# A change to a kernel

A Trainium2 kernel in raw Bass. Each change is traced through the code before it is run; then its result is given, and at the end why.

## The inputs

From the reference program:

~~~python
kernel_name = 'mk_dlrm_tower_d1_rec_r8_4e8bcf'
~~~

The reference program's inputs, by name, type and shape:

~~~text
r_gnn_feature: float32 [512, 128]
ids: int32 [512, 33]
tbl_0: float32 [1250, 128]
tbl_1: float32 [12500, 128]
tbl_2: float32 [1000, 128]
tbl_3: float32 [12500, 128]
tbl_4: float32 [1000, 128]
tbl_5: float32 [12500, 128]
tbl_6: float32 [1000, 128]
tbl_7: float32 [12500, 128]
tbl_8: float32 [125000, 128]
tbl_9: float32 [12500, 128]
tbl_10: float32 [1250, 128]
tbl_11: float32 [1000, 128]
tbl_12: float32 [1000, 128]
tbl_13: float32 [12500, 128]
tbl_14: float32 [1250, 128]
tbl_15: float32 [12500, 128]
tbl_16: float32 [1000, 128]
tbl_17: float32 [1250, 128]
tbl_18: float32 [12500, 128]
tbl_19: float32 [1250, 128]
tbl_20: float32 [1000, 128]
tbl_21: float32 [1000, 128]
tbl_22: float32 [1000, 128]
tbl_23: float32 [1000, 128]
tbl_24: float32 [1250, 128]
tbl_25: float32 [1250, 128]
tbl_26: float32 [1250, 128]
tbl_27: float32 [1250, 128]
tbl_28: float32 [1000, 128]
tbl_29: float32 [1250, 128]
tbl_30: float32 [1000, 128]
tbl_31: float32 [1250, 128]
tbl_32: float32 [1000, 128]
W_top1: float32 [384, 512]
b_top1: float32 [512]
W_top2: float32 [512, 256]
b_top2: float32 [256]
W_top3: float32 [256, 1]
L0_rec_attn_W: float32 [128, 128]
L0_rec_attn_b: float32 [128]
~~~

## The kernel

This version passes the check below. Parts that the changes do not touch are left out, as marked.

~~~python
from contextlib import ExitStack
import numpy as np
import concourse.bass as bass
from concourse import mybir
BATCH = 512
FIELDS = 33
DIM = 128
TILE = 128
TILES = BATCH // TILE
SHIFTS = FIELDS // 2
PAIRS = SHIFTS * FIELDS
WIDE = FIELDS + SHIFTS
QUAD = 4
QUADS = TILE // QUAD
BODIES = QUADS // 2
DIRECT = 6
SPLIT = SHIFTS - DIRECT
DCOLS = DIRECT * FIELDS
SCOLS = SPLIT * FIELDS
HALF = PAIRS // 2
BANK = 512
GROUPS = 8
YPAIRS = 8
YCOLS = 2 * FIELDS
TPAIRS = TILE // 4
EARLY = BATCH - TILE
SQUARE = FIELDS * FIELDS
FIRST_SIDE = 5
LAST_SIDE = FIRST_SIDE + GROUPS
XFIELDS = 4
PRO = 10
SIDE = 2 * GROUPS + 2
HID1 = 512
HID2 = 256
def field_attention_tower(nc, gnn, ids, tables, w1, b1, w2, b2, w3, attn_w, attn_b, out):
    f32 = mybir.dt.float32
    f32r = mybir.dt.float32r
    ALU = mybir.AluOpType
    ACT = mybir.ActivationFunctionType
    AX = mybir.AxisListType.X
    AP = bass.AP
    rows_dram = nc.dram_tensor("rows_scratch", (TILES, TILE, FIELDS * DIM), f32)
    square_dram = nc.dram_tensor("square_scratch", (TILES, TILE, SQUARE), f32)
    with ExitStack() as ctx:
        def sb(name, shape, dt=f32):
            return ctx.enter_context(nc.sbuf_tensor(name, shape, dt))
        def sem(name):
            return ctx.enter_context(nc.semaphore(name))
        ids_sb = sb("ids_sb", [128, TILES, FIELDS], mybir.dt.int32)
        rows = sb("rows", [128, FIELDS, DIM])
        stage = sb("stage", [128, XFIELDS * DIM])
        emb = [sb(f"emb{i}", [128, TILE * WIDE]) for i in range(3)]
        prod_d = sb("prod_d", [128, 2, QUAD * DCOLS])
        prod_s = sb("prod_s", [128, 2, QUAD * SCOLS])
# ... lines 55 to 58 left out
        gT = sb("gT", [128, BATCH])
# ... lines 60 to 71 left out
        inv_total = sb("inv_total", [128, 1])
        square = sb("square", [128, WIDE * FIELDS])
        folded = expd
        yrows = sb("yrows", [2 * FIELDS, YPAIRS, DIM])
        ymat = sb("ymat", [2 * FIELDS, YPAIRS, YCOLS])
        ytmp = sb("ytmp", [128, 2, YPAIRS * FIELDS])
        z_raw = sb("z_raw", [128, BATCH])
        w3_sb = sb("w3_sb", [128, 2])
        b1_sb = sb("b1_sb", [128, 4])
        b2_sb = sb("b2_sb", [128, 2])
        tail_rows = [v[0:2 * FIELDS, 0:TPAIRS * DIM].rearrange("p (m d) -> p m d", d=DIM)
                     for v in (rows[:, :, :].rearrange("p f d -> p (f d)"), emb[1])]
        tail_mat = emb[2][0:2 * FIELDS, 0:2 * TPAIRS * YCOLS].rearrange("p (m i) -> p m i", i=YCOLS)
        zT = emb[1][:, TPAIRS * DIM:TPAIRS * DIM + BATCH]
        w1_sb = diag[0][:, 0:3 * HID1].rearrange("p (c n) -> p c n", c=3)
        w2_sb = diag[0][:, 3 * HID1:3 * HID1 + 4 * HID2].rearrange("p (c n) -> p c n", c=4)
        h1 = fm[:, :, :].rearrange("p a n -> p (a n)")[:, 0:4 * BATCH]
        h2 = fm[:, :, :].rearrange("p a n -> p (a n)")[:, 4 * BATCH:6 * BATCH]
        y_sb = ytmp[0:1, :, :].rearrange("p h n -> p (h n)")[:, 0:BATCH]
        ps = ctx.enter_context(nc.psum_tensor("ps", [128, 4, BANK], f32))
        ps_sc = ctx.enter_context(nc.psum_tensor("ps_sc", [128, 2, BANK], f32))
        ps_y = ctx.enter_context(nc.psum_tensor("ps_y", [128, 2, BANK], f32))
# ... lines 94 to 119 left out
        s_band = sem("s_band")
# ... lines 121 to 123 left out
        s_ylo = sem("s_ylo")
        s_y = sem("s_y")
        s_ymul = sem("s_ymul")
        s_z = sem("s_z")
        s_tail_rows = sem("s_tail_rows")
        s_tail_zero = sem("s_tail_zero")
        s_tail_mat = sem("s_tail_mat")
        s_tail_y = sem("s_tail_y")
        s_tail_ymul = sem("s_tail_ymul")
        s_tail_z = sem("s_tail_z")
        s_mlp = sem("s_mlp")
        s_mlpact = sem("s_mlpact")
        s_out = sem("s_out")
        def segments():
            for t in range(TILES):
                for k, n in ((0, 1), (1, 1), (2, 1), (3, 1), (4, 1), (FIRST_SIDE, 1), (FIRST_SIDE + 1, 1), (FIRST_SIDE + 2, GROUPS - 2),
                             (LAST_SIDE, 1), (LAST_SIDE + 1, 1), (LAST_SIDE + 2, 1)):
                    yield t, k, n
        def run(eng, body):
            for t, k, n in segments():
                if n == 1:
                    body(t, k, k)
                else:
                    with eng.Fori(0, n) as i:
                        body(t, k + i, k)
        def wait(eng, s, v):
            if not isinstance(v, int) or v > 0:
                eng.wait_ge(s, v)
        def side_x(t, k0):
            return t < TILES - 1 and FIRST_SIDE <= k0 <= LAST_SIDE
        def side_y(t, k0):
            return t > 0 and FIRST_SIDE <= k0 < LAST_SIDE
        def store_square(eng, t, stored):
            dst = square_dram[t]
            eng.dma_start(dst[:, 0:SHIFTS * FIELDS], folded[:, :]).then_inc(stored, 16)
            eng.dma_start(dst[:, SHIFTS * FIELDS:SQUARE], square[:, SHIFTS * FIELDS:SQUARE]).then_inc(stored, 16)
        block = ctx.enter_context(nc.Block())
        @block.sync
        def _(sp):
# ... lines 163 to 170 left out
            def pick_load(t, k, q):
                sp.wait_ge(s_diag, t + 1)
                wait(sp, s_scores, 2 * (BODIES * t + k) + q - 1)
                sp.dma_start(pick[:, q, :], diag[t % 2][:, bass.ds((2 * k + q) * 128, 128)]).then_inc(s_pick[q], 16)
            def side_loads(t, g):
                wait(sp, s_y, 2 * (GROUPS * t + g))
                for r in range(2):
                    lane = slice(FIELDS * r, FIELDS * (r + 1))
                    src = AP(tensor=rows_dram, offset=t * TILE * FIELDS * DIM + (16 * g + r) * FIELDS * DIM,
                             ap=[[DIM, FIELDS], [2 * FIELDS * DIM, YPAIRS], [1, DIM]])
                    sp.dma_start(yrows[lane, :, :], src).then_inc(s_ylo, 16)
                    src = AP(tensor=square_dram, offset=t * TILE * SQUARE + (16 * g + r) * SQUARE,
                             ap=[[FIELDS, FIELDS], [2 * SQUARE, YPAIRS], [1, FIELDS]])
                    sp.dma_start(ymat[lane, :, lane], src).then_inc(s_ylo, 16)
            def body(t, k, k0):
                pick_load(t, k, 0)
                pick_load(t, k, 1)
                if FIRST_SIDE - 1 <= k0 < LAST_SIDE and t < TILES - 1:
                    if k0 == FIRST_SIDE - 1:
                        sp.wait_ge(s_gather, 16 * FIELDS * (t + 1))
                    sp.wait_ge(s_xpose, PRO + SIDE * t + 2 * (k - FIRST_SIDE + 1))
                    if k0 == LAST_SIDE - 1:
                        sp.dma_start(stage[:, 0:DIM], rows[:, FIELDS - 1, :]).then_inc(s_stage, 16)
                    else:
                        sp.dma_start(stage[:, :], rows[:, bass.ds(XFIELDS * (k - FIRST_SIDE + 1), XFIELDS), :]
                                     .rearrange("p f d -> p (f d)")).then_inc(s_stage, 16)
                if FIRST_SIDE - 1 <= k0 < LAST_SIDE - 1 and t > 0:
                    if k0 == FIRST_SIDE - 1:
                        sp.wait_ge(s_rows_out, 16 * t)
                        sp.wait_ge(s_square_out, 32 * t)
                    side_loads(t - 1, k - FIRST_SIDE + 1)
            for t in range(TILES):
                for k in range(FIRST_SIDE):
                    body(t, k, k)
                if t == TILES - 1:
                    sp.wait_ge(s_rows_out, 16 * TILES)
                    sp.wait_ge(s_stage, 16 * (GROUPS + 1) * (TILES - 1))
                    sp.wait_ge(s_z, 2 * GROUPS * (TILES - 2))
                    for h in range(2):
                        for r in range(2):
                            src = AP(tensor=rows_dram, offset=(t * TILE + 2 * TPAIRS * h + r) * FIELDS * DIM,
                                     ap=[[DIM, FIELDS], [2 * FIELDS * DIM, TPAIRS], [1, DIM]])
                            sp.dma_start(tail_rows[h][FIELDS * r:FIELDS * (r + 1), :, :], src).then_inc(s_tail_rows, 16)
                    for q in range(2):
                        sp.wait_ge(s_pick[q], 16 * BODIES * t)
                    sp.dma_start(w1_sb, w1.rearrange("(c p) n -> p c n", p=128)).then_inc(s_mlpload, 16)
                    sp.dma_start(w2_sb, w2.rearrange("(c p) n -> p c n", p=128)).then_inc(s_mlpload, 16)
                with sp.Fori(FIRST_SIDE, LAST_SIDE - 1) as k:
                    body(t, k, FIRST_SIDE)
                for k in range(LAST_SIDE - 1, BODIES):
                    body(t, k, k)
            t = TILES - 1
            sp.wait_ge(s_square, TILES)
            store_square(sp, t, s_square_last)
            sp.wait_ge(s_square_last, 32)
            sp.wait_ge(s_tail_zero, 1)
            for r in range(2):
                lane = slice(FIELDS * r, FIELDS * (r + 1))
                src = AP(tensor=square_dram, offset=(t * TILE + r) * SQUARE,
                         ap=[[FIELDS, FIELDS], [2 * SQUARE, 2 * TPAIRS], [1, FIELDS]])
                sp.dma_start(tail_mat[lane, :, lane], src).then_inc(s_tail_mat, 16)
            sp.wait_ge(s_mlpact, 16)
            sp.dma_start(out.rearrange("b o -> o b"), y_sb).then_inc(s_out, 16)
            sp.wait_ge(s_out, 16)
        @block.gpsimd
        def _(pool):
            pool.memset(ident[:, :], 0.0).then_inc(s_ident, 1)
            pool.wait_ge(s_ident, 1)
            pool.affine_select(out=ident[:, :], in_=ident[:, :], compare_op=ALU.not_equal, fill=1.0,
                               base=0, pattern=[[-1, 128]], channel_multiplier=1).then_inc(s_ident, 1)
            def gather(t, f):
                return pool.indirect_dma_start(
                    out=rows[:, f, :], out_offset=None, in_=tables[f],
                    in_offset=bass.IndirectOffsetOnAxis(ap=ids_sb[:, t, f:f + 1], axis=0))
            pool.wait_ge(s_ids, 16)
            for f in range(FIELDS):
                gather(0, f).then_inc(s_field[f // XFIELDS], 16)
            for i, s in enumerate(s_field):
                pool.wait_ge(s, 16 * min(XFIELDS, FIELDS - XFIELDS * i))
            pool.dma_start(rows_dram[0], rows[:, :, :].rearrange("p f d -> p (f d)")).then_inc(s_rows_out, 16)
            for t in range(1, TILES):
                pool.wait_ge(s_rows_out, 16 * t)
                if t == 1:
                    pool.wait_ge(s_xpose, PRO)
                else:
                    pool.wait_ge(s_stage, 16 * (GROUPS + 1) * (t - 1))
                for f in range(FIELDS):
                    gather(t, f).then_inc(s_gather, 16)
                pool.wait_ge(s_gather, 16 * FIELDS * t)
                pool.dma_start(rows_dram[t], rows[:, :, :].rearrange("p f d -> p (f d)")).then_inc(s_rows_out, 16)
                if t >= 2:
                    pool.wait_ge(s_square, t - 1)
                    store_square(pool, t - 2, s_square_out)
            pool.wait_ge(s_square, TILES - 1)
            store_square(pool, TILES - 2, s_square_out)
            pool.wait_ge(s_z, 2 * GROUPS * (TILES - 1))
            pool.memset(tail_mat, 0.0).then_inc(s_tail_zero, 1)
        @block.vector
        def _(dve):
            nc.vector.memset(diag[0][:, :], 0.0).then_inc(s_zero, 1)
            nc.vector.memset(diag[1][:, :], 0.0).then_inc(s_zero, 1)
            nc.vector.memset(square[:, :], 0.0).then_inc(s_zero, 1)
            nc.vector.memset(ymat[:, :, :], 0.0).then_inc(s_zero, 1)
            dve.wait_ge(s_split_w, 2)
            nc.vector.tensor_tensor(w_lo[:, :], wT[:, :], w_hi[:, :], ALU.subtract).then_inc(s_split_w, 1)
            def products(dst, t, k, q, first, count):
                e, row = emb[t % 3], TILE * WIDE
                at = (2 * k + q) * WIDE
                a = AP(tensor=e, offset=at, ap=[[row, 128], [32 * WIDE, QUAD], [0, count], [1, FIELDS]])
                b = AP(tensor=e, offset=at + first, ap=[[row, 128], [32 * WIDE, QUAD], [1, count], [1, FIELDS]])
                o = dst.rearrange("p (g s i) -> p g s i", g=QUAD, i=FIELDS)
                return nc.vector.tensor_tensor(o, a, b, ALU.mult)
            def low_half(n, q):
                wait(dve, s_prod_s, n + 1)
                wait(dve, s_high, 2 * (n + 1))
                wait(dve, s_main, 3 * (n - 1))
                nc.vector.tensor_tensor(low[:, q, :], prod_s[:, q, :], high[:, q, :],
                                        ALU.subtract).then_inc(s_low, 1)
            def y_half(t, g, h):
                at = 2 * (GROUPS * t + g) + h
                dve.wait_ge(s_y, at + 1)
                wait(dve, s_z, at - 1)
                e = AP(tensor=emb[t % 3], offset=(16 * g + 8 * h) * WIDE,
                       ap=[[TILE * WIDE, 128], [WIDE, 8], [1, FIELDS]])
                nc.vector.tensor_tensor(ytmp[:, h, :].rearrange("p (b i) -> p b i", i=FIELDS), e,
                                        ps_y[:, h, 0:8 * FIELDS].rearrange("p (b i) -> p b i", i=FIELDS),
                                        ALU.mult).then_inc(s_ymul, 1)
                dve.wait_ge(s_ymul, at + 1)
                nc.vector.tensor_reduce(z_raw[:, bass.ds(TILE * t + 16 * g + 8 * h, 8)],
                                        ytmp[:, h, :].rearrange("p (b i) -> p b i", i=FIELDS),
                                        axis=AX, op=ALU.add).then_inc(s_z, 1)
            def softmax_max(t):
                dve.wait_ge(s_sc_out, t + 1)
                nc.vector.tensor_reduce(neg_max[:, :], scores[:, :], axis=AX, op=ALU.max,
                                        negate=True).then_inc(s_max, 1)
            def softmax_scale(t):
                dve.wait_ge(s_exp, t + 1)
                nc.vector.reciprocal(inv_total[:, :], total[:, :]).then_inc(s_inv, 1)
                dve.wait_ge(s_inv, t + 1)
                wait(dve, s_square_out, 32 * t)
                band = AP(tensor=square, offset=FIELDS,
                          ap=[[WIDE * FIELDS, 128], [FIELDS, SHIFTS], [FIELDS + 1, FIELDS]])
                nc.vector.tensor_scalar(band, expd[:, :].rearrange("p (s i) -> p s i", i=FIELDS),
                                        inv_total[:, 0:1], None, ALU.mult).then_inc(s_band, 1)
                dve.wait_ge(s_band, t + 1)
                nc.vector.tensor_tensor(folded[:, :], square[:, 0:SHIFTS * FIELDS],
                                        square[:, SQUARE:SQUARE + SHIFTS * FIELDS], ALU.add).then_inc(s_square, 1)
            def body(t, k, k0):
                if k0 == 0:
                    dve.wait_ge(s_emb, t + 1)
                    if t == 0:
                        dve.wait_ge(s_copied, PRO)
                if t > 0 and k0 == 2:
                    softmax_max(t - 1)
                if t > 0 and k0 == 3:
                    softmax_scale(t - 1)
                for q in range(2):
                    n = 2 * (BODIES * t + k) + q
                    if t == 0 and k0 == 0 and q == 0:
                        products(prod_d[:, q, :], t, k, q, 1, DIRECT).then_inc(s_prod_d, 1)
                    wait(dve, s_low, n - 1)
                    products(prod_s[:, q, :], t, k, q, DIRECT + 1, SPLIT).then_inc(s_prod_s, 1)
                    if t > 0 or k0 > 0 or q > 0:
                        low_half(n - 1, 1 - q)
                        wait(dve, s_main, 3 * (n - 2) + 1)
                        products(prod_d[:, q, :], t, k, q, 1, DIRECT).then_inc(s_prod_d, 1)
                    if t > 0 and FIRST_SIDE < k0 <= LAST_SIDE:
                        y_half(t - 1, k - FIRST_SIDE - 1, q)
            dve.wait_ge(s_zero, 4)
            run(dve, body)
            low_half(2 * BODIES * TILES - 1, 1)
            softmax_max(TILES - 1)
            softmax_scale(TILES - 1)
            for g in range(GROUPS):
                bank = (ps_y, ps_sc)[g % 2]
                dve.wait_ge(s_tail_y, g + 1)
                wait(dve, s_z, 2 * GROUPS * (TILES - 1))
                e = AP(tensor=emb[(TILES - 1) % 3], offset=16 * g * WIDE,
                       ap=[[TILE * WIDE, 128], [8 * WIDE, 2], [WIDE, 8], [1, FIELDS]])
                wait(dve, s_tail_z, g)
                nc.vector.tensor_tensor(ytmp[:, :, :].rearrange("p h (b i) -> p h b i", i=FIELDS), e,
                                        bank[:, :, 0:8 * FIELDS].rearrange("p h (b i) -> p h b i", i=FIELDS),
                                        ALU.mult).then_inc(s_tail_ymul, 1)
                dve.wait_ge(s_tail_ymul, g + 1)
                nc.vector.tensor_reduce(z_raw[:, EARLY + 16 * g:EARLY + 16 * (g + 1)],
                                        ytmp[:, :, :].rearrange("p h (b i) -> p (h b) i", i=FIELDS),
                                        axis=AX, op=ALU.add).then_inc(s_tail_z, 1)
        @block.scalar
        def _(act):
            def emb_copy(e, f, n, src):
                dst = AP(tensor=e, offset=f, ap=[[TILE * WIDE, 128], [1, n], [WIDE, TILE]])
                return nc.scalar.activation(dst, src, ACT.Copy)
            def emb_repeat(t, copied):
                act.wait_ge(s_copied, copied)
                v = emb[t % 3][:, :].rearrange("p (b f) -> p b f", f=WIDE)
                nc.scalar.activation(v[:, :, FIELDS:WIDE], v[:, :, 0:SHIFTS], ACT.Copy).then_inc(s_emb, 1)
            def make_diag(t, copied):
                act.wait_ge(s_copied, copied)
                if t >= 2:
                    for q in range(2):
# ... lines 371 to 408 left out
            def scores_out(t):
                act.wait_ge(s_scores, QUADS * (t + 1))
                wait(act, s_exp, t)
                nc.scalar.activation(scores[:, :].rearrange("p (c n) -> p c n", c=2), ps_sc[:, :, 0:HALF],
                                     ACT.Copy).then_inc(s_sc_out, 1)
            def exponentials(t):
                act.wait_ge(s_max, t + 1)
                wait(act, s_square_out, 32 * t)
                nc.scalar.activation(expd[:, :], scores[:, :], ACT.Exp, bias=neg_max[:, 0:1],
                                     accum_out=total[:, 0:1]).then_inc(s_exp, 1)
# ... lines 419 to 440 left out
            def body(t, k, k0, dt, dk, dk0):
                for q in range(2):
                    if dt >= 0:
                        drain_start(dt, dk, q)
                    if q == 0 and t > 0 and k0 == 1:
                        scores_out(t - 1)
                    high_half(2 * (BODIES * t + k) + q, q, 0)
                    if dt >= 0:
                        drain_end(dt, dk, dk0, q)
                    high_half(2 * (BODIES * t + k) + q, q, 1)
                if t > 0 and k0 == 2:
                    exponentials(t - 1)
# ... lines 453 to 460 left out
                drain_end(TILES - 1, BODIES - 1, BODIES - 1, q)
            scores_out(TILES - 1)
            act.wait_ge(s_mlpload, 80)
            act.wait_ge(s_z, 2 * GROUPS * (TILES - 1))
            nc.scalar.activation(zT[:, 0:EARLY], z_raw[:, 0:EARLY], ACT.Copy, scale=100.0).then_inc(s_mlpact, 1)
            exponentials(TILES - 1)
            def hidden1(c0, n, done, bank):
                for m in range(4):
                    act.wait_ge(s_mlp, done + m + 1)
                    nc.scalar.activation(h1[:, m * BATCH + c0:m * BATCH + c0 + n], bank(m), ACT.Relu,
                                         bias=b1_sb[:, m:m + 1]).then_inc(s_mlpact, 1)
            def hidden2(c0, n, done, bank):
                for m in range(2):
                    act.wait_ge(s_mlp, done + m + 1)
                    nc.scalar.activation(h2[:, m * BATCH + c0:m * BATCH + c0 + n], bank(m), ACT.Relu,
                                         bias=b2_sb[:, m:m + 1]).then_inc(s_mlpact, 1)
            hidden1(0, EARLY, 0, lambda m: ps[:, m, 0:EARLY])
            hidden2(0, EARLY, 4, lambda m: ps[:, m, 0:EARLY])
            act.wait_ge(s_mlp, 7)
            act.wait_ge(s_tail_z, GROUPS)
            nc.scalar.activation(zT[:, EARLY:BATCH], z_raw[:, EARLY:BATCH], ACT.Copy, scale=100.0).then_inc(s_mlpact, 1)
            nc.scalar.activation(y_sb[:, 0:EARLY], ps[0:1, 2, 0:EARLY], ACT.Copy).then_inc(s_mlpact, 1)
            act.wait_ge(s_mlp, 11)
            hidden1(EARLY, TILE, 7, lambda m: ps[:, 3, m * TILE:(m + 1) * TILE])
            act.wait_ge(s_mlp, 13)
            hidden2(EARLY, TILE, 11, lambda m: ps[:, 0, m * TILE:(m + 1) * TILE])
            act.wait_ge(s_mlp, 14)
            nc.scalar.activation(y_sb[:, EARLY:BATCH], ps[0:1, 1, 0:TILE], ACT.Copy).then_inc(s_mlpact, 1)
        @block.tensor
        def _(pe):
            pe.wait_ge(s_ident, 2)
            pe.wait_ge(s_wload, 48)
            nc.tensor.transpose(ps[:, 0, 0:128], wn[:, :], ident[:, :])
            nc.tensor.transpose(ps[:, 0, 128:256], gnn_sb[:, 0, :], ident[:, :]).then_inc(s_xpose, 1)
            for v in range(1, PRO):
                f, n = XFIELDS * (v - 1), min(XFIELDS, FIELDS - XFIELDS * (v - 1))
# ... lines 497 to 504 left out
            def multiply(t, k, k0, q, steps):
                n = 2 * (BODIES * t + k) + q
                for j in steps:
                    m = 3 * n + j
                    slot = (3 * q + j) % 2
                    if j == 0:
                        pe.wait_ge(s_prod_d, n + 1)
                    if j == 1:
                        pe.wait_ge(s_low, n + 1)
                    if j < 2 and t == 0 and k0 == 0 and q == 0:
                        pe.wait_ge(s_copied, PRO)
                    elif j < 2 or not side_x(t, k0):
                        wait(pe, s_relu, m - 1)
                    if j == 1 and t < TILES - 1 and FIRST_SIDE <= k0 <= LAST_SIDE + 1 and (q == 0 or k0 <= LAST_SIDE):
                        pe.wait_ge(s_copied, PRO + SIDE * t + 2 * (k - FIRST_SIDE) + q)
                    if j == 0:
                        for c in range(2):
                            last = nc.tensor.matmul(ps[:, 2 * slot + c, 0:2 * DCOLS], wT[:, :],
                                                    prod_d[:, q, c * 2 * DCOLS:(c + 1) * 2 * DCOLS],
                                                    start=True, stop=True)
                    else:
                        for a, (w, p) in enumerate(((w_hi, high), (w_hi, low), (w_lo, high))):
                            for c in range(2):
                                g = 2 * (j - 1) + c
                                last = nc.tensor.matmul(ps[:, 2 * slot + c, 0:SCOLS], w[:, :],
                                                        p[:, q, g * SCOLS:(g + 1) * SCOLS],
                                                        start=(a == 0), stop=(a == 2))
                    last.then_inc(s_main, 1)
            def transposes(t, k, k0, q):
                slot = q % 2
                pe.wait_ge(s_relu, 3 * (2 * (BODIES * t + k) + q) + 1)
                if q == 0:
                    pe.wait_ge(s_stage, 16 * ((GROUPS + 1) * t + k - FIRST_SIDE + 1))
                if k0 < LAST_SIDE:
                    for c in range(2):
                        last = nc.tensor.transpose(ps[:, 2 * slot + c, SCOLS:SCOLS + TILE],
                                                   stage[:, (2 * q + c) * DIM:(2 * q + c + 1) * DIM], ident[:, :])
                elif q == 0:
                    last = nc.tensor.transpose(ps[:, 2 * slot, SCOLS:SCOLS + TILE], stage[:, 0:DIM], ident[:, :])
                else:
                    last = nc.tensor.transpose(ps[:, 2 * slot, SCOLS:SCOLS + TILE], gnn_sb[:, t + 1, :], ident[:, :])
                last.then_inc(s_xpose, 1)
            def score(n, q, first, last_quad):
                pe.wait_ge(s_relu, 3 * n + 3)
                for c in range(2):
                    for g in range(QUAD):
                        last = nc.tensor.matmul(ps_sc[32 * g:32 * g + 32, c, 0:HALF],
                                                pick[:, q, 32 * g:32 * g + 32],
                                                fm[:, q, g * PAIRS + c * HALF:g * PAIRS + (c + 1) * HALF],
                                                start=first, stop=last_quad)
                last.then_inc(s_scores, 1)
            def y_multiply(t, g, h):
                at = 2 * (GROUPS * t + g) + h
                if h == 0:
                    pe.wait_ge(s_ylo, 64 * (GROUPS * t + g + 1))
                wait(pe, s_ymul, at - 1)
                for m in range(YPAIRS // 2):
                    last = nc.tensor.matmul(ps_y[:, h, m * YCOLS:(m + 1) * YCOLS], yrows[:, YPAIRS // 2 * h + m, :],
                                            ymat[:, YPAIRS // 2 * h + m, :], start=True, stop=True)
                last.then_inc(s_y, 1)
            def body(t, k, k0):
                for q in range(2):
                    n = 2 * (BODIES * t + k) + q
                    multiply(t, k, k0, q, (0, 1))
                    if t > 0 or k0 > 0 or q > 0:
                        pe.wait_ge(s_pick[1 - q], 16 * (BODIES * t + k + q))
                        first = k0 == 0 and q == 1
                        if first and t > 0:
                            pe.wait_ge(s_sc_out, t)
                        score(n - 1, 1 - q, first, k0 == 0 and q == 0)
                    if side_x(t, k0):
                        transposes(t, k, k0, q)
                    multiply(t, k, k0, q, (2,))
                    if side_y(t, k0):
                        y_multiply(t - 1, k - FIRST_SIDE, q)
            run(pe, body)
            pe.wait_ge(s_pick[1], 16 * BODIES * TILES)
            score(2 * BODIES * TILES - 1, 1, False, True)
            def layer1(c0, n, bank):
                for m in range(4):
                    for c, rhs in enumerate((gT, zT, gT)):
                        last = nc.tensor.matmul(bank(m), w1_sb[:, c, m * 128:(m + 1) * 128], rhs[:, c0:c0 + n],
                                                start=(c == 0), stop=(c == 2))
                    last.then_inc(s_mlp, 1)
            def layer2(m, c0, n, bank):
                for c in range(4):
                    last = nc.tensor.matmul(bank(m), w2_sb[:, c, m * 128:(m + 1) * 128],
                                            h1[:, c * BATCH + c0:c * BATCH + c0 + n], start=(c == 0), stop=(c == 3))
                last.then_inc(s_mlp, 1)
            def layer3(c0, n, bank):
                for c in range(2):
                    last = nc.tensor.matmul(bank, w3_sb[:, c:c + 1], h2[:, c * BATCH + c0:c * BATCH + c0 + n],
                                            start=(c == 0), stop=(c == 1))
                last.then_inc(s_mlp, 1)
            pe.wait_ge(s_mlpload, 80)
            pe.wait_ge(s_mlpact, 1)
            pe.wait_ge(s_relu, 3 * QUADS * TILES)
            layer1(0, EARLY, lambda m: ps[:, m, 0:EARLY])
            pe.wait_ge(s_tail_rows, 64)
            pe.wait_ge(s_tail_mat, 32)
            pe.wait_ge(s_sc_out, TILES)
            for g in range(GROUPS):
                bank = (ps_y, ps_sc)[g % 2]
                wait(pe, s_tail_ymul, g - 1)
                for m in range(YPAIRS):
                    at = YPAIRS * g + m
                    c, h = m % (YPAIRS // 2), m // (YPAIRS // 2)
                    last = nc.tensor.matmul(bank[:, h, c * YCOLS:(c + 1) * YCOLS],
                                            tail_rows[at // TPAIRS][:, at % TPAIRS, :], tail_mat[:, at, :],
                                            start=True, stop=True)
                last.then_inc(s_tail_y, 1)
                if g in (2, 4):
                    pe.wait_ge(s_mlpact, 5)
                    layer2((g - 2) // 2, 0, EARLY, lambda m: ps[:, m, 0:EARLY])
            pe.wait_ge(s_mlpact, 7)
            layer3(0, EARLY, ps[0:1, 2, 0:EARLY])
            pe.wait_ge(s_mlpact, 8)
            layer1(EARLY, TILE, lambda m: ps[:, 3, m * TILE:(m + 1) * TILE])
            pe.wait_ge(s_mlpact, 13)
            for m in range(2):
                layer2(m, EARLY, TILE, lambda m: ps[:, 0, m * TILE:(m + 1) * TILE])
            pe.wait_ge(s_mlpact, 15)
            layer3(EARLY, TILE, ps[0:1, 1, 0:TILE])
def kernel(**inputs):
    import numpy as _np
    import concourse.bacc as _bacc
    from concourse import mybir as _mybir
    from concourse.bass_utils import run_bass_kernel_spmd as _run
    nc = _bacc.Bacc("TRN2", target_bir_lowering=False, num_devices=1)
    arrays, aps = {}, {}
    for name, value in inputs.items():
        a = _np.ascontiguousarray(value)
        arrays[f"in_{name}_dram"] = a
        aps[name] = nc.dram_tensor(f"in_{name}_dram", a.shape, _mybir.dt.from_np(a.dtype), kind="ExternalInput").ap()
    out = nc.dram_tensor("out_0_dram", (BATCH, 1), _mybir.dt.float32, kind="ExternalOutput").ap()
    field_attention_tower(nc, aps["r_gnn_feature"], aps["ids"], [aps[f"tbl_{f}"] for f in range(FIELDS)],
                          aps["W_top1"], aps["b_top1"], aps["W_top2"], aps["b_top2"], aps["W_top3"],
                          aps["L0_rec_attn_W"], aps["L0_rec_attn_b"], out)
    r = _run(nc, [arrays], core_ids=[0])
    return r.results[0]["out_0_dram"]
~~~

## The check

Each version is built for the chip and then run in the instruction-level simulator with its race detector on. The run must end, and the outputs must be finite and agree with the reference within bounds. A version can fail by a data race, a semaphore race, a deadlock, NaN or inf, wrong values, a read of memory that it has not written, or a refusal by the build. The simulator fills memory that was never written with NaN and refuses most reads of bytes that still belong to an earlier tile.

## Change 1, to the kernel above

~~~diff
--- before.py
+++ after.py
@@ -19,10 +19,16 @@
 SCOLS = SPLIT * FIELDS
 HALF = PAIRS // 2
 BANK = 512
-GROUPS = 8
-YPAIRS = 8
-YCOLS = 2 * FIELDS
-TPAIRS = TILE // 4
+STACK = 3
+YTRIPLES = 3
+YROWS = STACK * YTRIPLES
+YCOLS = STACK * FIELDS
+YSHARES = -(-TILE // YROWS)
+YREST = TILE - (YSHARES - 1) * YROWS
+GROUPS = (YSHARES + 1) // 2
+YLOADS = (GROUPS - 1) * 2 * STACK + 2 * YREST
+TSTACKS = -(-TILE // STACK)
+TGROUP = 8
 EARLY = BATCH - TILE
 SQUARE = FIELDS * FIELDS
 FIRST_SIDE = 5
@@ -72,17 +78,16 @@
         inv_total = sb("inv_total", [128, 1])
         square = sb("square", [128, WIDE * FIELDS])
         folded = expd
-        yrows = sb("yrows", [2 * FIELDS, YPAIRS, DIM])
-        ymat = sb("ymat", [2 * FIELDS, YPAIRS, YCOLS])
-        ytmp = sb("ytmp", [128, 2, YPAIRS * FIELDS])
-        z_raw = sb("z_raw", [128, BATCH])
+        yrows = sb("yrows", [YCOLS, 2 * YTRIPLES, DIM])
+        ymat = sb("ymat", [YCOLS, 2 * YTRIPLES, YCOLS])
+        ytmp = sb("ytmp", [128, 2, YROWS * FIELDS])
+        zT = sb("zT", [128, BATCH])
         w3_sb = sb("w3_sb", [128, 2])
         b1_sb = sb("b1_sb", [128, 4])
         b2_sb = sb("b2_sb", [128, 2])
-        tail_rows = [v[0:2 * FIELDS, 0:TPAIRS * DIM].rearrange("p (m d) -> p m d", d=DIM)
-                     for v in (rows[:, :, :].rearrange("p f d -> p (f d)"), emb[1])]
-        tail_mat = emb[2][0:2 * FIELDS, 0:2 * TPAIRS * YCOLS].rearrange("p (m i) -> p m i", i=YCOLS)
-        zT = emb[1][:, TPAIRS * DIM:TPAIRS * DIM + BATCH]
+        tail_rows = emb[1][0:YCOLS, 0:TSTACKS * DIM].rearrange("p (m d) -> p m d", d=DIM)
+        tail_mat = emb[2][0:YCOLS, 0:TSTACKS * YCOLS].rearrange("p (m i) -> p m i", i=YCOLS)
+        tail_tmp = prod_s[:, 0, 0:TGROUP * YCOLS]
         w1_sb = diag[0][:, 0:3 * HID1].rearrange("p (c n) -> p c n", c=3)
         w2_sb = diag[0][:, 3 * HID1:3 * HID1 + 4 * HID2].rearrange("p (c n) -> p c n", c=4)
         h1 = fm[:, :, :].rearrange("p a n -> p (a n)")[:, 0:4 * BATCH]
@@ -173,15 +178,18 @@
                 wait(sp, s_scores, 2 * (BODIES * t + k) + q - 1)
                 sp.dma_start(pick[:, q, :], diag[t % 2][:, bass.ds((2 * k + q) * 128, 128)]).then_inc(s_pick[q], 16)
             def side_loads(t, g):
-                wait(sp, s_y, 2 * (GROUPS * t + g))
-                for r in range(2):
+                wait(sp, s_y, YSHARES * t + 2 * g)
+                last = isinstance(g, int) and g == GROUPS - 1
+                n = 1 if last else 2 * YTRIPLES
+                for r in range(YREST if last else STACK):
+                    row = t * TILE + 2 * YROWS * g + r
                     lane = slice(FIELDS * r, FIELDS * (r + 1))
-                    src = AP(tensor=rows_dram, offset=t * TILE * FIELDS * DIM + (16 * g + r) * FIELDS * DIM,
-                             ap=[[DIM, FIELDS], [2 * FIELDS * DIM, YPAIRS], [1, DIM]])
-                    sp.dma_start(yrows[lane, :, :], src).then_inc(s_ylo, 16)
-                    src = AP(tensor=square_dram, offset=t * TILE * SQUARE + (16 * g + r) * SQUARE,
-                             ap=[[FIELDS, FIELDS], [2 * SQUARE, YPAIRS], [1, FIELDS]])
-                    sp.dma_start(ymat[lane, :, lane], src).then_inc(s_ylo, 16)
+                    src = AP(tensor=rows_dram, offset=row * (FIELDS * DIM),
+                             ap=[[DIM, FIELDS], [STACK * FIELDS * DIM, n], [1, DIM]])
+                    sp.dma_start(yrows[lane, 0:n, :], src).then_inc(s_ylo, 16)
+                    src = AP(tensor=square_dram, offset=row * SQUARE,
+                             ap=[[FIELDS, FIELDS], [STACK * SQUARE, n], [1, FIELDS]])
+                    sp.dma_start(ymat[lane, 0:n, lane], src).then_inc(s_ylo, 16)
             def body(t, k, k0):
                 pick_load(t, k, 0)
                 pick_load(t, k, 1)
@@ -205,31 +213,32 @@
                 if t == TILES - 1:
                     sp.wait_ge(s_rows_out, 16 * TILES)
                     sp.wait_ge(s_stage, 16 * (GROUPS + 1) * (TILES - 1))
-                    sp.wait_ge(s_z, 2 * GROUPS * (TILES - 2))
-                    for h in range(2):
-                        for r in range(2):
-                            src = AP(tensor=rows_dram, offset=(t * TILE + 2 * TPAIRS * h + r) * FIELDS * DIM,
-                                     ap=[[DIM, FIELDS], [2 * FIELDS * DIM, TPAIRS], [1, DIM]])
-                            sp.dma_start(tail_rows[h][FIELDS * r:FIELDS * (r + 1), :, :], src).then_inc(s_tail_rows, 16)
+                    sp.wait_ge(s_z, YSHARES * (TILES - 2))
+                    for r in range(STACK):
+                        n = -(-(TILE - r) // STACK)
+                        src = AP(tensor=rows_dram, offset=(t * TILE + r) * FIELDS * DIM,
+                                 ap=[[DIM, FIELDS], [STACK * FIELDS * DIM, n], [1, DIM]])
+                        sp.dma_start(tail_rows[FIELDS * r:FIELDS * (r + 1), 0:n, :], src).then_inc(s_tail_rows, 16)
                     for q in range(2):
                         sp.wait_ge(s_pick[q], 16 * BODIES * t)
                     sp.dma_start(w1_sb, w1.rearrange("(c p) n -> p c n", p=128)).then_inc(s_mlpload, 16)
                     sp.dma_start(w2_sb, w2.rearrange("(c p) n -> p c n", p=128)).then_inc(s_mlpload, 16)
-                with sp.Fori(FIRST_SIDE, LAST_SIDE - 1) as k:
+                with sp.Fori(FIRST_SIDE, LAST_SIDE - 2) as k:
                     body(t, k, FIRST_SIDE)
-                for k in range(LAST_SIDE - 1, BODIES):
+                for k in range(LAST_SIDE - 2, BODIES):
                     body(t, k, k)
             t = TILES - 1
             sp.wait_ge(s_square, TILES)
             store_square(sp, t, s_square_last)
             sp.wait_ge(s_square_last, 32)
             sp.wait_ge(s_tail_zero, 1)
-            for r in range(2):
+            for r in range(STACK):
+                n = -(-(TILE - r) // STACK)
                 lane = slice(FIELDS * r, FIELDS * (r + 1))
                 src = AP(tensor=square_dram, offset=(t * TILE + r) * SQUARE,
-                         ap=[[FIELDS, FIELDS], [2 * SQUARE, 2 * TPAIRS], [1, FIELDS]])
-                sp.dma_start(tail_mat[lane, :, lane], src).then_inc(s_tail_mat, 16)
-            sp.wait_ge(s_mlpact, 16)
+                         ap=[[FIELDS, FIELDS], [STACK * SQUARE, n], [1, FIELDS]])
+                sp.dma_start(tail_mat[lane, 0:n, lane], src).then_inc(s_tail_mat, 16)
+            sp.wait_ge(s_mlpact, 14)
             sp.dma_start(out.rearrange("b o -> o b"), y_sb).then_inc(s_out, 16)
             sp.wait_ge(s_out, 16)
         @block.gpsimd
@@ -263,7 +272,7 @@
                     store_square(pool, t - 2, s_square_out)
             pool.wait_ge(s_square, TILES - 1)
             store_square(pool, TILES - 2, s_square_out)
-            pool.wait_ge(s_z, 2 * GROUPS * (TILES - 1))
+            pool.wait_ge(s_z, YSHARES * (TILES - 1))
             pool.memset(tail_mat, 0.0).then_inc(s_tail_zero, 1)
         @block.vector
         def _(dve):
@@ -286,18 +295,22 @@
                 wait(dve, s_main, 3 * (n - 1))
                 nc.vector.tensor_tensor(low[:, q, :], prod_s[:, q, :], high[:, q, :],
                                         ALU.subtract).then_inc(s_low, 1)
-            def y_half(t, g, h):
-                at = 2 * (GROUPS * t + g) + h
+            def y_part(t, g, h):
+                last = isinstance(g, int) and g == GROUPS - 1
+                return 2 * YROWS * g + YROWS * h, YREST if last else YROWS, YSHARES * t + 2 * g + h
+            def y_products(t, g, h):
+                row, n, at = y_part(t, g, h)
                 dve.wait_ge(s_y, at + 1)
-                wait(dve, s_z, at - 1)
-                e = AP(tensor=emb[t % 3], offset=(16 * g + 8 * h) * WIDE,
-                       ap=[[TILE * WIDE, 128], [WIDE, 8], [1, FIELDS]])
-                nc.vector.tensor_tensor(ytmp[:, h, :].rearrange("p (b i) -> p b i", i=FIELDS), e,
-                                        ps_y[:, h, 0:8 * FIELDS].rearrange("p (b i) -> p b i", i=FIELDS),
+                wait(dve, s_z, at if isinstance(g, int) and g + h == 0 else at - 1)
+                e = AP(tensor=emb[t % 3], offset=row * WIDE, ap=[[TILE * WIDE, 128], [WIDE, n], [1, FIELDS]])
+                nc.vector.tensor_tensor(ytmp[:, h, 0:n * FIELDS].rearrange("p (b i) -> p b i", i=FIELDS), e,
+                                        ps_y[:, h, 0:n * FIELDS].rearrange("p (b i) -> p b i", i=FIELDS),
                                         ALU.mult).then_inc(s_ymul, 1)
+            def y_sum(t, g, h):
+                row, n, at = y_part(t, g, h)
                 dve.wait_ge(s_ymul, at + 1)
-                nc.vector.tensor_reduce(z_raw[:, bass.ds(TILE * t + 16 * g + 8 * h, 8)],
-                                        ytmp[:, h, :].rearrange("p (b i) -> p b i", i=FIELDS),
+                nc.vector.tensor_reduce(zT[:, bass.ds(TILE * t + row, n)],
+                                        ytmp[:, h, 0:n * FIELDS].rearrange("p (b i) -> p b i", i=FIELDS),
                                         axis=AX, op=ALU.add).then_inc(s_z, 1)
             def softmax_max(t):
                 dve.wait_ge(s_sc_out, t + 1)
@@ -311,7 +324,7 @@
                 band = AP(tensor=square, offset=FIELDS,
                           ap=[[WIDE * FIELDS, 128], [FIELDS, SHIFTS], [FIELDS + 1, FIELDS]])
                 nc.vector.tensor_scalar(band, expd[:, :].rearrange("p (s i) -> p s i", i=FIELDS),
-                                        inv_total[:, 0:1], None, ALU.mult).then_inc(s_band, 1)
+                                        inv_total[:, 0:1], 100.0, ALU.mult, ALU.mult).then_inc(s_band, 1)
                 dve.wait_ge(s_band, t + 1)
                 nc.vector.tensor_tensor(folded[:, :], square[:, 0:SHIFTS * FIELDS],
                                         square[:, SQUARE:SQUARE + SHIFTS * FIELDS], ALU.add).then_inc(s_square, 1)
@@ -330,30 +343,37 @@
                         products(prod_d[:, q, :], t, k, q, 1, DIRECT).then_inc(s_prod_d, 1)
                     wait(dve, s_low, n - 1)
                     products(prod_s[:, q, :], t, k, q, DIRECT + 1, SPLIT).then_inc(s_prod_s, 1)
+                    if t > 0 and q == 0 and FIRST_SIDE + 1 < k0 <= LAST_SIDE:
+                        y_sum(t - 1, k - FIRST_SIDE - 2, 1)
+                    if t > 0 and q == 1 and FIRST_SIDE < k0 <= LAST_SIDE:
+                        y_sum(t - 1, k - FIRST_SIDE - 1, 0)
                     if t > 0 or k0 > 0 or q > 0:
                         low_half(n - 1, 1 - q)
                         wait(dve, s_main, 3 * (n - 2) + 1)
                         products(prod_d[:, q, :], t, k, q, 1, DIRECT).then_inc(s_prod_d, 1)
-                    if t > 0 and FIRST_SIDE < k0 <= LAST_SIDE:
-                        y_half(t - 1, k - FIRST_SIDE - 1, q)
+                    if t > 0 and FIRST_SIDE < k0 <= LAST_SIDE and (k0 < LAST_SIDE or q == 0):
+                        y_products(t - 1, k - FIRST_SIDE - 1, q)
             dve.wait_ge(s_zero, 4)
             run(dve, body)
             low_half(2 * BODIES * TILES - 1, 1)
             softmax_max(TILES - 1)
             softmax_scale(TILES - 1)
-            for g in range(GROUPS):
-                bank = (ps_y, ps_sc)[g % 2]
-                dve.wait_ge(s_tail_y, g + 1)
-                wait(dve, s_z, 2 * GROUPS * (TILES - 1))
-                e = AP(tensor=emb[(TILES - 1) % 3], offset=16 * g * WIDE,
-                       ap=[[TILE * WIDE, 128], [8 * WIDE, 2], [WIDE, 8], [1, FIELDS]])
-                wait(dve, s_tail_z, g)
-                nc.vector.tensor_tensor(ytmp[:, :, :].rearrange("p h (b i) -> p h b i", i=FIELDS), e,
-                                        bank[:, :, 0:8 * FIELDS].rearrange("p h (b i) -> p h b i", i=FIELDS),
+            for g in range(0, TSTACKS, TGROUP):
+                bank, step = (ps_y, ps_sc)[g // TGROUP % 2], g // TGROUP
+                dve.wait_ge(s_tail_y, step + 1)
+                wait(dve, s_tail_z, step)
+                first, n = STACK * g, min(STACK * TGROUP, TILE - STACK * g)
+                halves = 2 if n == STACK * TGROUP else 1
+                rows_of = n // halves
+                e = AP(tensor=emb[(TILES - 1) % 3], offset=first * WIDE,
+                       ap=[[TILE * WIDE, 128], [rows_of * WIDE, halves], [WIDE, rows_of], [1, FIELDS]])
+                tmp = tail_tmp[:, 0:n * FIELDS]
+                nc.vector.tensor_tensor(tmp.rearrange("p (h b i) -> p h b i", h=halves, i=FIELDS), e,
+                                        bank[:, 0:halves, 0:rows_of * FIELDS].rearrange("p h (b i) -> p h b i", i=FIELDS),
                                         ALU.mult).then_inc(s_tail_ymul, 1)
-                dve.wait_ge(s_tail_ymul, g + 1)
-                nc.vector.tensor_reduce(z_raw[:, EARLY + 16 * g:EARLY + 16 * (g + 1)],
-                                        ytmp[:, :, :].rearrange("p h (b i) -> p (h b) i", i=FIELDS),
+                dve.wait_ge(s_tail_ymul, step + 1)
+                nc.vector.tensor_reduce(zT[:, EARLY + first:EARLY + first + n],
+                                        tmp.rearrange("p (b i) -> p b i", i=FIELDS),
                                         axis=AX, op=ALU.add).then_inc(s_tail_z, 1)
         @block.scalar
         def _(act):
@@ -461,8 +481,6 @@
                 drain_end(TILES - 1, BODIES - 1, BODIES - 1, q)
             scores_out(TILES - 1)
             act.wait_ge(s_mlpload, 80)
-            act.wait_ge(s_z, 2 * GROUPS * (TILES - 1))
-            nc.scalar.activation(zT[:, 0:EARLY], z_raw[:, 0:EARLY], ACT.Copy, scale=100.0).then_inc(s_mlpact, 1)
             exponentials(TILES - 1)
             def hidden1(c0, n, done, bank):
                 for m in range(4):
@@ -477,15 +495,12 @@
             hidden1(0, EARLY, 0, lambda m: ps[:, m, 0:EARLY])
             hidden2(0, EARLY, 4, lambda m: ps[:, m, 0:EARLY])
             act.wait_ge(s_mlp, 7)
-            act.wait_ge(s_tail_z, GROUPS)
-            nc.scalar.activation(zT[:, EARLY:BATCH], z_raw[:, EARLY:BATCH], ACT.Copy, scale=100.0).then_inc(s_mlpact, 1)
+            act.wait_ge(s_z, YSHARES * (TILES - 1))
             nc.scalar.activation(y_sb[:, 0:EARLY], ps[0:1, 2, 0:EARLY], ACT.Copy).then_inc(s_mlpact, 1)
-            act.wait_ge(s_mlp, 11)
-            hidden1(EARLY, TILE, 7, lambda m: ps[:, 3, m * TILE:(m + 1) * TILE])
-            act.wait_ge(s_mlp, 13)
-            hidden2(EARLY, TILE, 11, lambda m: ps[:, 0, m * TILE:(m + 1) * TILE])
+            hidden1(EARLY, TILE, 7, lambda m: ps[:, m, 0:TILE])
+            hidden2(EARLY, TILE, 11, lambda m: ps_y[:, m, 0:TILE])
             act.wait_ge(s_mlp, 14)
-            nc.scalar.activation(y_sb[:, EARLY:BATCH], ps[0:1, 1, 0:TILE], ACT.Copy).then_inc(s_mlpact, 1)
+            nc.scalar.activation(y_sb[:, EARLY:BATCH], ps_sc[0:1, 0, 0:TILE], ACT.Copy).then_inc(s_mlpact, 1)
         @block.tensor
         def _(pe):
             pe.wait_ge(s_ident, 2)
@@ -554,18 +569,22 @@
                                                 start=first, stop=last_quad)
                 last.then_inc(s_scores, 1)
             def y_multiply(t, g, h):
-                at = 2 * (GROUPS * t + g) + h
+                last_group = isinstance(g, int) and g == GROUPS - 1
+                at = YSHARES * t + 2 * g + h
                 if h == 0:
-                    pe.wait_ge(s_ylo, 64 * (GROUPS * t + g + 1))
-                wait(pe, s_ymul, at - 1)
-                for m in range(YPAIRS // 2):
-                    last = nc.tensor.matmul(ps_y[:, h, m * YCOLS:(m + 1) * YCOLS], yrows[:, YPAIRS // 2 * h + m, :],
-                                            ymat[:, YPAIRS // 2 * h + m, :], start=True, stop=True)
+                    pe.wait_ge(s_ylo, 16 * (YLOADS * (t + 1) if last_group else YLOADS * t + 2 * STACK * (g + 1)))
+                wait(pe, s_ymul, at if isinstance(g, int) and g + h == 0 else at - 1)
+                lanes = (YREST if last_group else STACK) * FIELDS
+                for m in range(1 if last_group else YTRIPLES):
+                    last = nc.tensor.matmul(ps_y[:, h, m * YCOLS:m * YCOLS + lanes], yrows[0:lanes, YTRIPLES * h + m, :],
+                                            ymat[0:lanes, YTRIPLES * h + m, 0:lanes], start=True, stop=True)
                 last.then_inc(s_y, 1)
             def body(t, k, k0):
                 for q in range(2):
                     n = 2 * (BODIES * t + k) + q
                     multiply(t, k, k0, q, (0, 1))
+                    if side_y(t, k0) and (k0 < LAST_SIDE - 1 or q == 0):
+                        y_multiply(t - 1, k - FIRST_SIDE, q)
                     if t > 0 or k0 > 0 or q > 0:
                         pe.wait_ge(s_pick[1 - q], 16 * (BODIES * t + k + q))
                         first = k0 == 0 and q == 1
@@ -575,56 +594,55 @@
                     if side_x(t, k0):
                         transposes(t, k, k0, q)
                     multiply(t, k, k0, q, (2,))
-                    if side_y(t, k0):
-                        y_multiply(t - 1, k - FIRST_SIDE, q)
             run(pe, body)
             pe.wait_ge(s_pick[1], 16 * BODIES * TILES)
             score(2 * BODIES * TILES - 1, 1, False, True)
-            def layer1(c0, n, bank):
+            def layer1(c0, n, bank, chunks):
                 for m in range(4):
-                    for c, rhs in enumerate((gT, zT, gT)):
-                        last = nc.tensor.matmul(bank(m), w1_sb[:, c, m * 128:(m + 1) * 128], rhs[:, c0:c0 + n],
-                                                start=(c == 0), stop=(c == 2))
+                    for c in chunks:
+                        last = nc.tensor.matmul(bank(m), w1_sb[:, c, m * 128:(m + 1) * 128],
+                                                (gT, zT, gT)[c][:, c0:c0 + n], start=(c == 0), stop=(c == 1))
+                    if 1 in chunks:
+                        last.then_inc(s_mlp, 1)
+            def layer2(c0, n, bank, relus):
+                for m in range(2):
+                    for c in range(4):
+                        pe.wait_ge(s_mlpact, relus + c + 1)
+                        last = nc.tensor.matmul(bank(m), w2_sb[:, c, m * 128:(m + 1) * 128],
+                                                h1[:, c * BATCH + c0:c * BATCH + c0 + n], start=(c == 0), stop=(c == 3))
                     last.then_inc(s_mlp, 1)
-            def layer2(m, c0, n, bank):
-                for c in range(4):
-                    last = nc.tensor.matmul(bank(m), w2_sb[:, c, m * 128:(m + 1) * 128],
-                                            h1[:, c * BATCH + c0:c * BATCH + c0 + n], start=(c == 0), stop=(c == 3))
-                last.then_inc(s_mlp, 1)
-            def layer3(c0, n, bank):
+            def layer3(c0, n, bank, relus):
                 for c in range(2):
+                    pe.wait_ge(s_mlpact, relus + c + 1)
                     last = nc.tensor.matmul(bank, w3_sb[:, c:c + 1], h2[:, c * BATCH + c0:c * BATCH + c0 + n],
                                             start=(c == 0), stop=(c == 1))
                 last.then_inc(s_mlp, 1)
             pe.wait_ge(s_mlpload, 80)
-            pe.wait_ge(s_mlpact, 1)
+            pe.wait_ge(s_z, YSHARES * (TILES - 1))
             pe.wait_ge(s_relu, 3 * QUADS * TILES)
-            layer1(0, EARLY, lambda m: ps[:, m, 0:EARLY])
-            pe.wait_ge(s_tail_rows, 64)
-            pe.wait_ge(s_tail_mat, 32)
+            layer1(0, EARLY, lambda m: ps[:, m, 0:EARLY], (0, 2, 1))
+            pe.wait_ge(s_mlpact, 4)
+            layer2(0, EARLY, lambda m: ps[:, m, 0:EARLY], 0)
+            layer3(0, EARLY, ps[0:1, 2, 0:EARLY], 4)
+            pe.wait_ge(s_mlpact, 7)
+            layer1(EARLY, TILE, lambda m: ps[:, m, 0:TILE], (0, 2))
+            pe.wait_ge(s_tail_rows, 16 * STACK)
+            pe.wait_ge(s_tail_mat, 16 * STACK)
             pe.wait_ge(s_sc_out, TILES)
-            for g in range(GROUPS):
-                bank = (ps_y, ps_sc)[g % 2]
-                wait(pe, s_tail_ymul, g - 1)
-                for m in range(YPAIRS):
-                    at = YPAIRS * g + m
-                    c, h = m % (YPAIRS // 2), m // (YPAIRS // 2)
-                    last = nc.tensor.matmul(bank[:, h, c * YCOLS:(c + 1) * YCOLS],
-                                            tail_rows[at // TPAIRS][:, at % TPAIRS, :], tail_mat[:, at, :],
+            for g in range(0, TSTACKS, TGROUP):
+                bank, step = (ps_y, ps_sc)[g // TGROUP % 2], g // TGROUP
+                wait(pe, s_tail_ymul, step - 1)
+                for at in range(g, min(g + TGROUP, TSTACKS)):
+                    c, h = (at - g) % (TGROUP // 2), (at - g) // (TGROUP // 2)
+                    lanes = min(STACK, TILE - STACK * at) * FIELDS
+                    last = nc.tensor.matmul(bank[:, h, c * YCOLS:c * YCOLS + lanes],
+                                            tail_rows[0:lanes, at, :], tail_mat[0:lanes, at, 0:lanes],
                                             start=True, stop=True)
                 last.then_inc(s_tail_y, 1)
-                if g in (2, 4):
-                    pe.wait_ge(s_mlpact, 5)
-                    layer2((g - 2) // 2, 0, EARLY, lambda m: ps[:, m, 0:EARLY])
-            pe.wait_ge(s_mlpact, 7)
-            layer3(0, EARLY, ps[0:1, 2, 0:EARLY])
-            pe.wait_ge(s_mlpact, 8)
-            layer1(EARLY, TILE, lambda m: ps[:, 3, m * TILE:(m + 1) * TILE])
-            pe.wait_ge(s_mlpact, 13)
-            for m in range(2):
-                layer2(m, EARLY, TILE, lambda m: ps[:, 0, m * TILE:(m + 1) * TILE])
-            pe.wait_ge(s_mlpact, 15)
-            layer3(EARLY, TILE, ps[0:1, 1, 0:TILE])
+            pe.wait_ge(s_tail_z, -(-TSTACKS // TGROUP))
+            layer1(EARLY, TILE, lambda m: ps[:, m, 0:TILE], (1,))
+            layer2(EARLY, TILE, lambda m: ps_y[:, m, 0:TILE], 7)
+            layer3(EARLY, TILE, ps_sc[0:1, 0, 0:TILE], 11)
 def kernel(**inputs):
     import numpy as _np
     import concourse.bacc as _bacc
~~~

### Trace

1. The diff, hunk by hunk.
- Constants: STACK=3, YTRIPLES=3, YROWS=9, YCOLS=99, YSHARES=15, YREST=128-126=2, GROUPS=16//2=8, YLOADS=7*6+4=46, TSTACKS=43, TGROUP=8. LAST_SIDE stays 13.
- Buffers: `yrows`, `ymat`, `ytmp` resized; `z_raw` gone and `zT` now its own tensor; `tail_rows` is one view of emb[1]; `tail_tmp` is a view of prod_s.
- sync: `side_loads`, tail loads, the Fori bound, and the s_mlpact wait at the end (14).
- gpsimd: the s_z count before the tail_mat memset.
- vector: `y_half` split into `y_products` and `y_sum`, a 100.0 factor in `softmax_scale`, a new tail loop.
- scalar: the two zT copies removed, banks of the last MLP part moved.
- tensor: `y_multiply` reshaped and moved earlier in the body; MLP and tail reordered.
The helpers `segments` and `run` are in no hunk.

2. Space and shapes. Per partition, yrows goes from 4096 to 3072 B, ymat and ytmp each from 2112 to 2376 B, and zT replaces z_raw at 2048 B: a net fall of 496 B. tail_rows needs 43*128=5504 of 6272 columns, tail_mat 43*99=4257, tail_tmp 792 of 1320. One y share fills 3*99=297 fp32 columns and one tail half 4*99=396; the Trainium skill gives a bank 512 fp32 columns, so both fit. K=99 is within 128 partitions. These close.

3. Sync side loads. The call is `side_loads(t - 1, k - FIRST_SIDE + 1)` under `FIRST_SIDE - 1 <= k0 < LAST_SIDE - 1`, that is k=4..11 and g=0..7.
- k=4 is a Python integer, so g=0.
- `with sp.Fori(FIRST_SIDE, LAST_SIDE - 2) as k` covers k=5..10, g=1..6, not Python integers: six DMAs each.
- k=11 is now peeled, so g=7 is an int, `last` is true, n=1, and r runs over 2: four DMAs, rows 126 and 127.
The total per tile is 7*6+4=46 DMAs, or 736 on s_ylo. Rows of group g=6 end at 108+17=125. The count agrees with YLOADS.

4. Vector shares. `y_products(t - 1, k - FIRST_SIDE - 1, q)` has g=k-6. Segments give k=6 as an int (g=0), a Fori with k0=7 for k=7..12 (g=1..6), and k=13 as an int (g=7). At k0=13 the test `(k0 < LAST_SIDE or q == 0)` drops h=1, and `y_part` returns n=YREST=2. So Vector expects 15 shares per tile. For ytmp, products of share at wait for s_z >= at-1, so the sum of share at-2, which used the same half, is done. For tile boundaries, share 15t lies in half 0 after share 15t-1 also in half 0; the `g + h == 0` case waits for s_z >= at. This closes.

5. Tensor shares. Here g=k-FIRST_SIDE=k-5, one less of an offset than on Vector. Which trip has g=7? It is k=12. Is k=12 peeled on this engine? `segments` yields `(FIRST_SIDE + 2, GROUPS - 2)` = (7, 6), so `run` does `with eng.Fori(0, n) as i: body(t, k + i, k)` for k=7..12, all with k0=7. So k=12 is the last trip of the Fori, not a Python integer, and the body is traced once with k0=7.

6. Consequences in that one traced body. `if side_y(t, k0) and (k0 < LAST_SIDE - 1 or q == 0)` sees 7 < 12, so both q are emitted on every trip. In `y_multiply`, `last_group = isinstance(g, int) and g == GROUPS - 1` is false because g is a loop expression. The wait emitted is therefore `16 * (YLOADS * t + 2 * STACK * (g + 1))`.
First trips, tile argument 0 (t=1):
- k=5, g=0: 16*6=96.
- k=6, g=1: 16*12=192.
- k=7, g=2: 16*18=288.
- k=11, g=6: 16*42=672, met after seven full groups.
- k=12, g=7: 16*48=768.
Step 3 gives only 736 for this tile. The tensor queue needs 32 more.

7. Can anything else supply the 32? s_ylo is incremented on printed lines only in `side_loads`. The next calls are for t=2 at k=4, and `side_loads(1, 0)` first does `wait(sp, s_y, 15)`. By then s_y holds 14 (g=0..6, two each), since share g=7 is exactly what is blocked. Sync does not even get that far. Tensor stops at t=1, k=12, q=0, with n=2*(16+12)=56, before `score(n - 1, ...)`, now that y_multiply precedes it. s_scores is therefore 55. `pick_load(1, 12, 1)` waits for s_scores >= 2*28+1-1=56 and is blocked. Sync waits on Tensor and Tensor waits on Sync: a closed cycle.

8. Do the other engines break it? Vector's k=13 share waits for s_y >= 15, never reached. The omitted sync lines 163 to 170 precede `pick_load`; the printed count in the constant YLOADS, 46 per tile, matches `side_loads` alone, so they are not taken to add to s_ylo. The omitted Scalar lines could not raise s_ylo by a DMA of this kind on any printed evidence.

9. Does something fail earlier, in tile 0 or in t=1 before k=12? Tile 0 has `side_y` false, so only unchanged work runs, apart from the 100.0 in `softmax_scale`, which executes at t=1, k0=3. That is a tensor_scalar with a [P,1] pointer and an fp32 immediate, which the Trainium skill allows as scalar operands.
For t=1, k=5..11: is the earlier place of y_multiply a cycle? Group g is loaded at sync body k-1, behind picks needed by earlier scores and behind stage waits for transposes of tensor body k-1. At k=6 sync body 5 needs transposes of tensor body 5, which does not depend on group 1. No cycle. yrows reuse waits for s_y >= 15t+2g, all earlier shares. ps_y reuse waits for s_ymul >= at-1, the earlier reader of that half. ymat off-diagonal zeros come from the memset, and the lane blocks are rewritten only on their own columns.

10. The remaining places, briefly. The zT split writes columns 0:384 through `y_sum` and 384:512 in the tail, with s_z and s_tail_z waits before layer1 reads. The s_mlpact counts are 4+2+1+4+2+1=14, matching sync. The final `wait_ge(s_tail_z, 6)` matches six tail steps. Execution does not reach the layer1 reads, the s_mlpact counts or the tail.

11. Weighing. Sync and Vector have the short last group on a peeled trip; Tensor has it inside the Fori, where the integer test cannot hold. The wait for 768 against 736 fails on every schedule, at t=1, k=12, with no value or race fault found before it. The forecast is a hang with Tensor on s_ylo and Sync on s_scores.

Verdict before the run: it deadlocks (chance of passing: 4 in 100).

### Result

The version deadlocked.

~~~text
DeadlockException: Deadlock detected!
simulate(): machine quiescent with 7 timeline(s) still parked — deadlock:
  Core 0: PE waits for SP, SP waits for PE.
  The program has branches, so an instruction said to be still to come may never run.
  Core 0: PE is stuck at I-5366 (RegisterAlu, just before kernel.py:579): s_ylo (Sem139) is 736 and must be >= 768. SP I-375 (DMACopy, kernel.py:189) would add 16, but comes 37 instructions after I-318, where SP is stuck; 31 more instructions would add to it.
  Core 0: SP is stuck at I-318 (DMACopy, kernel.py:179): s_scores (Sem130) is 55 and must be >= 56. PE I-5388 (Matmult, kernel.py:566) adds 1 on each pass of its loop, and PE is stuck in that loop at I-5366; 52 more instructions would add to it.
  Core 0: DVE is stuck at I-1643 (EventSemaphore, just before kernel.py:306): s_y (Sem140) is 14 and must be >= 15. PE I-5370 (Matmult, kernel.py:579) adds 1 on each pass of its loop, and PE is stuck in that loop at I-5366; 13 more instructions would add to it.
  Core 0: PL is stuck at I-1016 (RegisterMove, just before kernel.py:251): s_stage (Sem116) is 272 and must be >= 288. SP I-320 (DMACopy, kernel.py:201) would add 16, but comes 1 instruction after I-318, where SP is stuck; 4 more instructions would add to it.
  Core 0: ACT is stuck at I-3154 (Activation, kernel.py:422): s_main (Sem126) is 170 and must be >= 171. PE I-5342 (Matmult, kernel.py:537) adds 1 on each pass of its loop, and PE is stuck in that loop at I-5366; 155 more instructions would add to it.
~~~

## Trying a fix

Steps 5 to 7 found this fault. PE at `s_ylo` 736 of 768 is the k=12 trip of their shared Fori; SP at `s_scores` 55 of 56 closes the cycle, and DVE at `s_y` 14 of 15 awaits the same short share. A repair must give PE an integer k=12; `run` can peel it.

~~~diff
--- before.py
+++ after.py
@@ -150,6 +150,7 @@
                     body(t, k, k)
                 else:
-                    with eng.Fori(0, n) as i:
+                    with eng.Fori(0, n - 1) as i:
                         body(t, k + i, k)
+                    body(t, k + n - 1, k + n - 1)
         def wait(eng, s, v):
             if not isinstance(v, int) or v > 0:
~~~

PE now traces k=12 with k0=12: g=7 is an integer, the wait is 736, one matmul covers 66 lanes and h=1 is dropped, giving 15 shares. DVE's k=12 keeps g=6 and its k=13 is unchanged. `segments` stays as it was for Scalar's left-out loop, which likely uses it. The tail's 48, 48, six steps and 14 activations balance on paper, but none of it has run yet, so a hidden race or cycle is the remaining risk. Chance of passing: 85 in 100.

The patched version passed the check.

The run confirms that the peel in `run` cures the hang: the short group's wait, single share and two-row product, and then the tail, all passed, though the patched version was not run on a chip. No order is added and no part of the change is given up. "A repair must give PE an integer k=12" is too strong: a layout in which every group is full would need no integer there. A fixed six-DMA count alone would balance only this tile's `s_ylo` wait, since Tensor would still make 16 shares a tile where `YSHARES` is 15. The forecast guessed at Scalar's left-out loop.

## Why change 1 failed

A size, count or wait chosen by `isinstance(g, int) and g == GROUPS - 1` takes effect only on a trip that its own engine traces with an integer. Sync's narrowed Fori gave it that; `segments`, with `run`, did not give it to Tensor. Before the change every group was full, so no test for a short group existed. By the code's counts a chip would hang too (not run); the Trainium skill's debugging-hangs page lists unsatisfiable semaphore waits as a cause.

The trace in hindsight. The forecast was right. Steps 3, 5, 6 and 7 decided it and hold, and step 7 closed the cycle. Step 8 rested on left-out sync and Scalar lines; the printed `s_ylo` value settles that they had added nothing by then. The tail in step 10 was not reached in the failing run; the patched version ran it to the end and passed, in the simulator only.

To carry over. When a change gives the last group of a loop a different size and selects it by a Python integer test, check on each engine separately that this group's trip is peeled, since the engines meet the same group at different loop indices.
